# Graph layer: normalise, gather, mean by destination, dense layers, residual add

A Trainium2 kernel in raw Bass, and a series of changes to it. Each change is traced through the code, then its result is given.

Five instruction streams, one per engine block, are ordered only by semaphores. A prologue normalises node rows chunk by chunk: VectorE takes the statistics and scales the first rows, ScalarE scales the rest into `hval`, and the result is split into two fp16 halves in `pair` and stored to `h_table`. The first ten edge groups gather raw rows of `x` and normalise them on the way, while later groups gather from `h_table` through four slots of `idx_slot` and `msgs`. TensorE multiplies each group by one-hot destination matrices into PSUM, VectorE adds the result into the sliding window `sums`, and each block of 256 nodes then takes its mean and passes through the dense layers and the residual. If the destinations do not fit the window, `general` sends every engine through a second pass over all blocks.

## The inputs

The reference program's inputs, by name, type and shape:

~~~text
x: float32 [12500, 128]
src: int32 [200000]
dst: int32 [200000]
L0_gnn_Wg: float32 [128, 128]
L0_gnn_Ws: float32 [128, 128]
L0_gnn_bg: float32 [128]
L0_gnn_W1: float32 [128, 512]
L0_gnn_b1: float32 [512]
L0_gnn_W2: float32 [512, 512]
L0_gnn_b2: float32 [512]
L0_gnn_W3: float32 [512, 128]
L0_gnn_b3: float32 [128]
~~~

## The kernel

This version passes the check below.

~~~python
from contextlib import ExitStack
import numpy as np
import concourse.bass as bass
from concourse import mybir
ALU = mybir.AluOpType
ACT = mybir.ActivationFunctionType
AX = mybir.AxisListType
F32 = mybir.dt.float32
F16 = mybir.dt.float16
I32 = mybir.dt.int32
P = 128
ROWS = 16
DVE_ROWS = 3
GT = 8
GPI = 4
AHEAD = 2
RAWG = 10
OWN = 4
BLK = 256
SPAN = 1024
SCALE = 1024.0
EPS = 1e-5
def at(eng, sem, value):
    if not isinstance(value, int) or value > 0:
        eng.wait_ge(sem, value)
def wait_alone(eng, sem, value, passed):
    eng.wait_ge(sem, value)
    eng.sem_inc(passed)
def gnn_program(nc, x, src, dst, Wg, Ws, bg, W1, b1, W2, b2, W3, b3, out):
    N, D = x.shape
    E = src.shape[0]
    H = W1.shape[1]
    HC = H // P
    NT = BLK // P
    TILES = -(-E // P)
    GROUPS = -(-TILES // GT)
    TURNS = -(-(GROUPS + AHEAD) // GPI)
    BLOCKS = -(-N // BLK)
    CHUNK = P * ROWS
    CHUNKS = N // CHUNK
    REST = N - CHUNKS * CHUNK
    RP, RR = REST // 2, 2
    TC = CHUNKS + 1
    IC = -(-TILES // P)
    FULLQ = (E // P) - (IC - 1) * P
    ODD = E % P
    TB = -(-IC // 4)
    RAWT = RAWG * GT
    assert D == P and TURNS == BLOCKS + 1 and REST and REST % 2 == 0 and ODD and TILES > RAWT + GPI * GT
    assert IC * P >= (GROUPS + 1) * GT
    assert RAWG == 3 * GPI - AHEAD and AHEAD % 2 == 0 and REST <= 2 * P and CHUNKS >= 3
    def tiles_in(g):
        return min(GT, TILES - g * GT) if isinstance(g, int) else GT
    def group(u, r):
        g = GPI * u + r - AHEAD
        return None if isinstance(g, int) and not 0 <= g < GROUPS else g
    with ExitStack() as ctx:
        def sb(name, shape, dt):
            return ctx.enter_context(nc.sbuf_tensor(name, shape, dt))
        def sem(name):
            return ctx.enter_context(nc.semaphore(name))
        table = nc.dram_tensor("h_table", (N, 2 * D), F16, kind="Internal").ap()
        wg = sb("wg", [P, D], F32)
        ws = sb("ws", [P, D], F32)
        w1 = sb("w1", [P, H], F32)
        w2 = sb("w2", [P, HC, H], F32)
        w3 = sb("w3", [P, HC, D], F32)
        bgc = sb("bgc", [P, 1], F32)
        b1c = sb("b1c", [P, HC], F32)
        b2c = sb("b2c", [P, HC], F32)
        b3r = sb("b3r", [1, D], F32)
        ident = sb("ident", [P, P], F32)
        ident16 = sb("ident16", [P, P], F16)
        iota = sb("iota", [P, BLK], F32)
        ones32 = sb("ones32", [1, P], F32)
        ones16 = sb("ones16", [P, P], F16)
        eps = sb("eps", [P, 1], F32)
        dense = sb("dense", [P, (2 * HC + 5) * BLK + NT * D], F32)
        msgs = sb("msgs", [P, GPI, GT, 2 * D], F16)
        stage = dense[:, 0:2 * IC * P].bitcast(I32).rearrange("p (k c e) -> p k c e", k=2, c=IC)
        stagef = msgs[:].rearrange("p r j d -> p (r j d)").bitcast(F32)[:, 0:2 * IC * P].rearrange(
            "p (k c e) -> p k c e", k=2, c=IC)
        raw_idx = sb("raw_idx", [P, RAWG, GT], I32)
        raw_dst = sb("raw_dst", [P, RAWG, GT], I32)
        idx_all = sb("idx_all", [P, IC * P], I32)
        dst_all = sb("dst_all", [P, IC * P], F32)
        rel_all = sb("rel_all", [P, GROUPS * GT], F32)
        base_all = sb("base_all", [P, GROUPS], F32)
        origin = sb("origin", [P, GPI * TURNS], F32)
        offset = sb("offset", [P, GROUPS], F32)
        offset_row = sb("offset_row", [1, GROUPS], I32)
        idx_slot = sb("idx_slot", [P, GPI, GT], I32)
        excess = sb("excess", [P, 4], F32)
        worst = sb("worst", [P, 1], F32)
        verdict = sb("verdict", [1, 1], F32)
        general = sb("general", [1, 1], I32)
        xin = sb("xin", [P, CHUNKS * ROWS + RR, D], F32)
        raw = sb("raw", [P, OWN, GT, D], F32)
        hval = sb("hval", [P, 2, ROWS, D], F32)
        pair = sb("pair", [P, 2, ROWS, 2 * D], F16)
        stats = sb("stats", [P, 2, ROWS, 6], F32)
        moments = sb("moments", [P, 2, ROWS, 2], F32)
        sdev = sb("sdev", [P, 2, ROWS], F32)
        scale = sb("scale", [P, 2, ROWS], F32)
        shift = sb("shift", [P, 2, ROWS], F32)
        onehot = sb("onehot", [P, 2, GT, P], F16)
        sums = sb("sums", [P, 2, SPAN], F32)
        tblk = sb("tblk", [P, NT, 2 * D], F16)
        xblk = sb("xblk", [P, NT, D], F32)
        tlast = pair[:, 0, 0:NT]
        xlast = hval[:, 0, 0:NT]
        h2T = dense[:, 0:HC * BLK].rearrange("p (c n) -> p c n", c=HC)
        h3T = dense[:, HC * BLK:2 * HC * BLK].rearrange("p (c n) -> p c n", c=HC)
        hownT, count, share, meanT, h1T = (dense[:, (2 * HC + k) * BLK:(2 * HC + k + 1) * BLK] for k in range(5))
        oblk = dense[:, (2 * HC + 5) * BLK:].rearrange("p (t d) -> p t d", t=NT)
        banks = ctx.enter_context(nc.psum_tensor("banks", [P, 8, 512], F32))
        seg_ps = [banks[:, b, 0:2 * P].rearrange("p (k w) -> p k w", k=2) for b in range(2)]
        own_ps = banks[:, 3, BLK:2 * BLK]
        out_ps = banks[:, 2, 0:BLK].rearrange("p (t d) -> p t d", t=NT)
        l1_ps = banks[:, 3, 0:BLK]
        l2_ps = [banks[:, 4 + c // 2, (c % 2) * BLK:(c % 2 + 1) * BLK] for c in range(HC)]
        l3_ps = [banks[:, 6 + c // 2, (c % 2) * BLK:(c % 2 + 1) * BLK] for c in range(HC)]
        turn_ps = [banks[:, b, :] for b in (4, 5, 6, 7, 0, 1, 2, 3)]
        excess_ps = banks[0:1, 5, 0:P]
        base_ps = banks[:, 4, 0:GROUPS]
        gen_sum_ps = banks[:, 0, 0:BLK]
        gen_count_ps = banks[:, 1, 0:BLK]
        weights_in = sem("weights_in")
        raw_idx_in = sem("raw_idx_in")
        raw_dst_in = sem("raw_dst_in")
        src_in = sem("src_in")
        dst_in = sem("dst_in")
        stage_padded = sem("stage_padded")
        stage_cast = sem("stage_cast")
        ident_zero = sem("ident_zero")
        ident_ready = sem("ident_ready")
        iota_ready = sem("iota_ready")
        consts_ready = sem("consts_ready")
        turned = sem("turned")
        idx_turned = sem("idx_turned")
        dst_turned = sem("dst_turned")
        dst_ready = sem("dst_ready")
        base_spread = sem("base_spread")
        base_ready = sem("base_ready")
        rel_ready = sem("rel_ready")
        offset_ready = sem("offset_ready")
        excess_part = sem("excess_part")
        worst_ready = sem("worst_ready")
        excess_turned = sem("excess_turned")
        verdict_ready = sem("verdict_ready")
        general_ready = sem("general_ready")
        x_in = [sem(f"x_in{s}") for s in range(TC)]
        raw_in = [sem(f"raw_in{s}") for s in range(RAWG)]
        stats_done = sem("stats_done")
        moments_done = sem("moments_done")
        sdev_ready = sem("sdev_ready")
        scale_done = sem("scale_done")
        shift_ready = sem("shift_ready")
        scaled = sem("scaled")
        dve_scaled = sem("dve_scaled")
        high_ready = sem("high_ready")
        pair_ready = sem("pair_ready")
        table_in = [sem(f"table_in{s}") for s in range(2)]
        sums_clear = sem("sums_clear")
        idx_ready = sem("idx_ready")
        issuing = sem("issuing")
        dve_passed = sem("dve_passed")
        gathered = [sem(f"gathered{s}") for s in range(GPI)]
        onehot_ready = sem("onehot_ready")
        seg_done = sem("seg_done")
        added = sem("added")
        moved = sem("moved")
        xblk_in = sem("xblk_in")
        tblk_in = sem("tblk_in")
        xlast_in = sem("xlast_in")
        tlast_in = sem("tlast_in")
        own_turned = sem("own_turned")
        hownT_ready = sem("hownT_ready")
        count_ready = sem("count_ready")
        share_ready = sem("share_ready")
        mean_ready = sem("mean_ready")
        l1_done = sem("l1_done")
        h1_ready = sem("h1_ready")
        l2_done = sem("l2_done")
        h2_ready = sem("h2_ready")
        l3_done = sem("l3_done")
        h3_ready = sem("h3_ready")
        l4_done = sem("l4_done")
        oblk_ready = sem("oblk_ready")
        out_in = sem("out_in")
        gen_idx_ready = sem("gen_idx_ready")
        gen_gathered = sem("gen_gathered")
        gen_onehot = sem("gen_onehot")
        gen_seg = sem("gen_seg")
        gen_moved = sem("gen_moved")
        x_chunk = x[0:CHUNKS * CHUNK, :].rearrange("(c p r) d -> c p r d", p=P, r=ROWS)
        t_chunk = table[0:CHUNKS * CHUNK, :].rearrange("(c p r) d -> c p r d", p=P, r=ROWS)
        x_rest = x[CHUNKS * CHUNK:N, :].rearrange("(p r) d -> p r d", r=RR)
        t_rest = table[CHUNKS * CHUNK:N, :].rearrange("(p r) d -> p r d", r=RR)
        def raw_rows(g):
            return raw[:, g] if g < OWN else xin[:, (g - OWN) * GT:(g - OWN + 1) * GT]
        def chunk_rows(c):
            if c < CHUNKS:
                return P, ROWS, xin[:, c * ROWS:(c + 1) * ROWS]
            if c == CHUNKS:
                return RP, RR, xin[:, CHUNKS * ROWS:CHUNKS * ROWS + RR]
            return P, GT, raw_rows(c - TC)
        def dve_rows(c):
            return max(1, DVE_ROWS * chunk_rows(c)[1] // ROWS)
        def table_whole(eng):
            for s in range(2):
                eng.wait_ge(table_in[s], 16 * ((TC + 1 - s) // 2))
        def over_turns(eng, step):
            for u in range(3):
                step(u, u - 2 if u >= 2 else None)
            with eng.Fori(3, TURNS - 1) as u:
                step(u, u - 2)
            step(TURNS - 1, TURNS - 3)
        def over_blocks(eng, step):
            step(0, 0)
            with eng.Fori(1, BLOCKS - 1) as m:
                step(m, m)
            step(BLOCKS - 1, BLOCKS - 1)
        def again_over_blocks(eng, step):
            with eng.Fori(0, BLOCKS - 1) as m:
                step(m, m + BLOCKS)
            step(BLOCKS - 1, 2 * BLOCKS - 1)
        def over_all_tiles(eng, m, step):
            step(0, m * TILES + 1)
            with eng.Fori(1, TILES - 1) as t:
                step(t, m * TILES + t + 1)
            step(TILES - 1, (m + 1) * TILES)
        def is_general(eng):
            eng.wait_ge(general_ready, 1)
            return eng.value_load(general[0:1, 0:1], min_val=0, max_val=1) > 0
        def block_rows(m):
            if isinstance(m, int) and m == BLOCKS - 1:
                left = N - m * BLK
                return [(t, min(P, left - t * P)) for t in range(NT) if left > t * P]
            return None
        def is_last(k):
            return isinstance(k, int) and k == BLOCKS - 1
        block = ctx.enter_context(nc.Block())
        @block.sync
        def _(sp):
            sp.dma_start(raw_idx[:], src[0:RAWT * P].rearrange("(g p j) -> p g j", p=P, j=GT)
                         ).then_inc(raw_idx_in, 16)
            for c in range(CHUNKS):
                sp.dma_start(xin[:, c * ROWS:(c + 1) * ROWS], x_chunk[c]).then_inc(x_in[c], 16)
            sp.dma_start(xin[0:RP, CHUNKS * ROWS:CHUNKS * ROWS + RR], x_rest).then_inc(x_in[CHUNKS], 16)
            for to, frm in ((wg[:], Wg), (ws[:], Ws), (w1[:], W1),
                            (w2[:], W2.rearrange("(k p) n -> p k n", p=P)),
                            (w3[:], W3.rearrange("(k p) n -> p k n", p=P)),
                            (bgc[:], bg.rearrange("(p o) -> p o", o=1)),
                            (b1c[:], b1.rearrange("(c p) -> p c", p=P)),
                            (b2c[:], b2.rearrange("(c p) -> p c", p=P)),
                            (b3r[:], b3.rearrange("(o d) -> o d", o=1))):
                sp.dma_start(to, frm, allow_slow_non_contiguous=frm is not W1).then_inc(weights_in, 16)
            for c in range(TC):
                s = c % 2
                p, rows, _held = chunk_rows(c)
                sp.wait_ge(pair_ready, c + 1)
                sp.dma_start(t_chunk[c] if c < CHUNKS else t_rest, pair[0:p, s, 0:rows]).then_inc(table_in[s], 16)
            def parts_of(m):
                parts = block_rows(m) or [(0, BLK)]
                return [(t, n, 16 * NT // len(parts)) for t, n in parts]
            def rows(dram, m, t, n):
                if n == BLK:
                    return dram[bass.ds(m * BLK, BLK), :].rearrange("(t p) d -> p t d", t=NT)
                return dram[m * BLK + t * P:m * BLK + t * P + n, :]
            def held(buf, t, n):
                return buf[:] if n == BLK else buf[0:n, t]
            def load_block(m, tbuf, tsem, xbuf, xsem):
                for t, n, inc in parts_of(m):
                    sp.dma_start(held(tbuf, t, n), rows(table, m, t, n)).then_inc(tsem, inc)
                for t, n, inc in parts_of(m):
                    sp.dma_start(held(xbuf, t, n), rows(x, m, t, n)).then_inc(xsem, inc)
            def store_block(m, k):
                sp.wait_ge(oblk_ready, k + 1)
                for t, n, inc in parts_of(m):
                    sp.dma_start(rows(out, m, t, n), held(oblk, t, n)).then_inc(out_in, inc)
            def dense_io(m, k):
                at(sp, oblk_ready, k)
                load_block(m, tblk, tblk_in, xblk, xblk_in)
                store_block(m, k)
            table_whole(sp)
            dense_io(0, 0)
            with sp.Fori(1, BLOCKS - 2) as m:
                dense_io(m, m)
            sp.wait_ge(oblk_ready, BLOCKS - 2)
            load_block(BLOCKS - 2, tblk, tblk_in, xblk, xblk_in)
            load_block(BLOCKS - 1, tlast, tlast_in, xlast, xlast_in)
            store_block(BLOCKS - 2, BLOCKS - 2)
            store_block(BLOCKS - 1, BLOCKS - 1)
            again = is_general(sp)
            sp.wait_ge(out_in, 16 * NT * BLOCKS)
            with sp.If(again):
                sp.sem_inc(tblk_in, 16 * NT)
                sp.sem_inc(xblk_in, 16 * NT)
                again_over_blocks(sp, dense_io)
                sp.wait_ge(out_in, 2 * 16 * NT * BLOCKS)
        @block.gpsimd
        def _(pool):
            nc.gpsimd.memset(ident[:], 0.0).then_inc(ident_zero, 1)
            pool.wait_ge(ident_zero, 1)
            nc.gpsimd.affine_select(out=ident[:], in_=ident[:], compare_op=ALU.not_equal, fill=1.0, base=0,
                                    pattern=[[-1, P]], channel_multiplier=1).then_inc(ident_ready, 1)
            nc.gpsimd.iota(iota[:], pattern=[[1, BLK]], base=0, channel_multiplier=0,
                           allow_small_or_imprecise_dtypes=True).then_inc(iota_ready, 1)
            pool.wait_ge(ident_ready, 1)
            nc.gpsimd.tensor_copy(ident16[:], ident[:]).then_inc(ident_ready, 1)
            nc.gpsimd.iota(origin[:], pattern=[[BLK, TURNS], [0, GPI]], base=-BLK, channel_multiplier=0,
                           allow_small_or_imprecise_dtypes=True).then_inc(iota_ready, 1)
            pool.wait_ge(raw_idx_in, 16)
            for g in range(RAWG):
                if g >= OWN:
                    for by in (scaled, dve_scaled):
                        pool.wait_ge(by, (g - OWN) * GT // ROWS + 1)
                for j in range(GT):
                    nc.gpsimd.indirect_dma_start(
                        out=raw_rows(g)[:, j, :], out_offset=None, in_=x,
                        in_offset=bass.IndirectOffsetOnAxis(ap=raw_idx[:, g, j:j + 1], axis=0),
                    ).then_inc(raw_in[g], 16)
            table_whole(pool)
            pool.wait_ge(turned, 2 * TB)
            def gather_step(u, m):
                for r in range(GPI):
                    g = group(u, r)
                    if g is None or isinstance(g, int) and g < RAWG:
                        continue
                    wait_alone(pool, idx_ready, g - RAWG + 1, issuing)
                    for j in range(tiles_in(g)):
                        nc.gpsimd.indirect_dma_start(
                            out=msgs[:, r, j, :], out_offset=None, in_=table,
                            in_offset=bass.IndirectOffsetOnAxis(ap=idx_slot[:, r, j:j + 1], axis=0),
                        ).then_inc(gathered[r], 16)
            over_turns(pool, gather_step)
            with pool.If(is_general(pool)):
                def gather_tile(t, n):
                    wait_alone(pool, gen_idx_ready, n, issuing)
                    nc.gpsimd.indirect_dma_start(
                        out=msgs[:, 0, 0, :], out_offset=None, in_=table,
                        in_offset=bass.IndirectOffsetOnAxis(ap=idx_slot[:, 0, 0:1], axis=0),
                    ).then_inc(gen_gathered, 16)
                with pool.Fori(0, BLOCKS) as m:
                    over_all_tiles(pool, m, gather_tile)
        @block.tensor
        def _(pe):
            pe.wait_ge(ident_ready, 1)
            for b in range(2 * TB):
                k, c0 = b // TB, b % TB * 4
                pe.wait_ge(stage_cast, k + 1)
                for c in range(c0, min(c0 + 4, IC)):
                    mm = nc.tensor.transpose(turn_ps[b][:, (c - c0) * P:(c - c0 + 1) * P],
                                             stagef[:, k, c, :], ident[:])
                mm.then_inc(turned, 1)
            pe.wait_ge(idx_turned, TB)
            pe.wait_ge(dst_ready, 1)
            pe.wait_ge(consts_ready, 1)
            nc.tensor.matmul(base_ps, ones32[:], dst_all[0:1, 0:GROUPS * GT:GT],
                             start=True, stop=True).then_inc(base_spread, 1)
            def segment(u, r):
                g = group(u, r)
                if g is None:
                    return
                b = r % 2
                n = tiles_in(g)
                if isinstance(g, int) and g < RAWG:
                    rows = pair[:, (TC + g) % 2]
                    arrived, count_in = pair_ready, TC + g + 1
                else:
                    rows = msgs[:, r]
                    arrived, count_in = gathered[r], 16 * GT * (u - 3) + 16 * n
                at(pe, added, g - 1)
                pe.wait_ge(onehot_ready, g + 1)
                pe.wait_ge(arrived, count_in)
                for j in range(n):
                    for half in range(2):
                        nc.tensor.matmul(seg_ps[b][:, 0], rows[:, j, half * D:(half + 1) * D],
                                         onehot[:, b, j, :], start=(j == 0 and half == 0),
                                         stop=(j == n - 1 and half == 1))
                for j in range(n):
                    mm = nc.tensor.matmul(seg_ps[b][:, 1], ones16[:], onehot[:, b, j, :],
                                          start=(j == 0), stop=(j == n - 1))
                mm.then_inc(seg_done, 1)
            def turn_own(k):
                if is_last(k):
                    pe.wait_ge(tlast_in, 16 * NT)
                else:
                    pe.wait_ge(tblk_in, 16 * NT * (k + 1))
                at(pe, h1_ready, k)
                tbuf = tlast if is_last(k) else tblk[:]
                for t in range(NT):
                    for half in range(2):
                        mm = nc.tensor.matmul(own_ps[:, t * P:(t + 1) * P], tbuf[:, t, half * D:(half + 1) * D],
                                              ident16[:], start=(half == 0), stop=(half == 1))
                mm.then_inc(own_turned, 1)
            def layer1(k):
                pe.wait_ge(hownT_ready, k + 1)
                nc.tensor.matmul(l1_ps, ws[:], hownT[:], start=True, stop=False)
                pe.wait_ge(mean_ready, k + 1)
                nc.tensor.matmul(l1_ps, wg[:], meanT[:], start=False, stop=True).then_inc(l1_done, 1)
            def layer2(k):
                pe.wait_ge(h1_ready, k + 1)
                for c in range(HC):
                    mm = nc.tensor.matmul(l2_ps[c], w1[:, c * P:(c + 1) * P], h1T[:], start=True, stop=True)
                    if c % 2:
                        mm.then_inc(l2_done, 1)
            def layer3(k):
                pe.wait_ge(h2_ready, HC * (k + 1))
                for c in range(HC):
                    for q in range(HC):
                        mm = nc.tensor.matmul(l3_ps[c], w2[:, q, c * P:(c + 1) * P], h2T[:, q],
                                              start=(q == 0), stop=(q == HC - 1))
                    if c % 2:
                        mm.then_inc(l3_done, 1)
            def layer4(k):
                at(pe, oblk_ready, k)
                for t in range(NT):
                    nc.tensor.matmul(out_ps[:, t], ones32[:], b3r[:], start=True, stop=False)
                    if t == 0:
                        pe.wait_ge(h3_ready, HC * (k + 1))
                    for q in range(HC):
                        mm = nc.tensor.matmul(out_ps[:, t], h3T[:, q, t * P:(t + 1) * P], w3[:, q],
                                              start=False, stop=(q == HC - 1))
                mm.then_inc(l4_done, 1)
            def general_sums(m):
                def sum_tile(t, n):
                    first = isinstance(t, int) and t == 0
                    last = isinstance(t, int) and t == TILES - 1
                    pe.wait_ge(gen_gathered, 16 * n)
                    pe.wait_ge(gen_onehot, n)
                    to_nodes = onehot[:, 0, 0:NT, :].rearrange("p t w -> p (t w)")
                    for half in range(2):
                        nc.tensor.matmul(gen_sum_ps, msgs[:, 0, 0, half * D:(half + 1) * D], to_nodes,
                                         start=(first and half == 0), stop=(last and half == 1))
                    nc.tensor.matmul(gen_count_ps, ones16[:], to_nodes, start=first, stop=last
                                     ).then_inc(gen_seg, 1)
                over_all_tiles(pe, m, sum_tile)
            def dense_block(m, k):
                turn_own(k)
                layer1(k)
                layer2(k)
                layer3(k)
                layer4(k)
            def step(u, m):
                early = m is not None and not (isinstance(u, int) and u == 2)
                if early:
                    turn_own(m)
                    layer1(m)
                    layer2(m)
                    layer3(m)
                    if not is_last(m + 1):
                        layer4(m)
                for r in range(GPI):
                    segment(u, r)
                if m is not None and (not early or is_last(m + 1)):
                    if not early:
                        turn_own(m)
                        layer1(m)
                        layer2(m)
                        layer3(m)
                    layer4(m)
                if isinstance(u, int) and u == 1:
                    pe.wait_ge(weights_in, 16 * 9)
                    pe.wait_ge(worst_ready, 1)
                    nc.tensor.matmul(excess_ps, worst[:], ident[:], start=True, stop=True
                                     ).then_inc(excess_turned, 1)
                    pe.wait_ge(general_ready, 1)
            pe.wait_ge(dst_turned, TB)
            pe.wait_ge(ident_ready, 2)
            over_turns(pe, step)
            dense_block(BLOCKS - 1, BLOCKS - 1)
            with pe.If(is_general(pe)):
                with pe.Fori(0, BLOCKS - 1) as m:
                    general_sums(m)
                    dense_block(m, m + BLOCKS)
                general_sums(BLOCKS - 1)
                dense_block(BLOCKS - 1, 2 * BLOCKS - 1)
        @block.scalar
        def _(act):
            act.dma_start(raw_dst[:], dst[0:RAWT * P].rearrange("(g p j) -> p g j", p=P, j=GT)
                          ).then_inc(raw_dst_in, 16)
            for k, (a, s) in enumerate(((src, src_in), (dst, dst_in))):
                act.dma_start(stage[:, k, 0:IC - 1, :],
                              a[0:(IC - 1) * P * P].rearrange("(c q e) -> q c e", q=P, e=P)).then_inc(s, 16)
                act.wait_ge(stage_padded, k + 1)
                act.dma_start(stage[0:FULLQ, k, IC - 1, :],
                              a[(IC - 1) * P * P:E - ODD].rearrange("(q e) -> q e", e=P)).then_inc(s, 16)
                act.dma_start(stage[FULLQ:FULLQ + 1, k, IC - 1, 0:ODD],
                              a[E - ODD:E].rearrange("(q e) -> q e", q=1)).then_inc(s, 16)
            def norm_sdev(c):
                s = c % 2
                p, rows, _held = chunk_rows(c)
                act.wait_ge(moments_done, c + 1)
                nc.scalar.activation(sdev[0:p, s, 0:rows], moments[0:p, s, 0:rows, 1], ACT.Sqrt,
                                     bias=eps[0:p, 0:1], scale=1 / SCALE ** 2).then_inc(sdev_ready, 1)
            def norm_scale(c):
                s = c % 2
                p, rows, held = chunk_rows(c)
                at(act, pair_ready, c - 1)
                act.wait_ge(shift_ready, c + 1)
                for r in range(dve_rows(c), rows):
                    ins = nc.scalar.activation(hval[0:p, s, r], held[0:p, r], ACT.Relu,
                                               bias=shift[0:p, s, r:r + 1], scale=scale[0:p, s, r:r + 1])
                ins.then_inc(scaled, 1)
                act.wait_ge(scaled, c + 1)
                act.wait_ge(dve_scaled, c + 1)
                if c - 2 >= TC:
                    act.wait_ge(seg_done, c - 2 - TC + 1)
                elif c >= 2:
                    act.wait_ge(table_in[s], 16 * (c // 2))
                nc.scalar.activation(pair[0:p, s, 0:rows, 0:D], hval[0:p, s, 0:rows], ACT.Relu
                                     ).then_inc(high_ready, 1)
            def cast_stage():
                for k, s in enumerate((src_in, dst_in)):
                    act.wait_ge(s, 48)
                    nc.scalar.copy(stagef[:, k], stage[:, k]).then_inc(stage_cast, 1)
            def take_dst():
                for q in range(TB):
                    n = min(4, IC - 4 * q)
                    act.wait_ge(turned, TB + q + 1)
                    nc.scalar.copy(dst_all[:, 4 * q * P:(4 * q + n) * P], turn_ps[TB + q][:, 0:n * P]
                                   ).then_inc(dst_turned, 1)
                act.wait_ge(dst_turned, TB)
                act.wait_ge(raw_dst_in, 16)
                nc.scalar.copy(dst_all[:, 0:RAWT], raw_dst[:].rearrange("p g j -> p (g j)")).then_inc(dst_ready, 1)
            def take_base():
                act.wait_ge(base_spread, 1)
                nc.scalar.copy(base_all[:], base_ps).then_inc(base_ready, 1)
            act.wait_ge(consts_ready, 1)
            norm_sdev(0)
            for c in range(TC + RAWG):
                if c + 1 < TC + RAWG:
                    norm_sdev(c + 1)
                norm_scale(c)
                if c == 1:
                    cast_stage()
                if c == TC - 3:
                    take_dst()
                if c == TC - 2:
                    take_base()
            act.wait_ge(weights_in, 16 * 9)
            def dense_block(m, k):
                act.wait_ge(own_turned, k + 1)
                nc.scalar.mul(hownT[:], own_ps, 1 / SCALE).then_inc(hownT_ready, 1)
                act.wait_ge(l1_done, k + 1)
                nc.scalar.activation(h1T[:], l1_ps, ACT.Relu, bias=bgc[:, 0:1]).then_inc(h1_ready, 1)
                for c in range(HC):
                    if c % 2 == 0:
                        act.wait_ge(l2_done, HC // 2 * k + c // 2 + 1)
                    nc.scalar.activation(h2T[:, c], l2_ps[c], ACT.Tanh, bias=b1c[:, c:c + 1]
                                         ).then_inc(h2_ready, 1)
                for c in range(HC):
                    if c % 2 == 0:
                        act.wait_ge(l3_done, HC // 2 * k + c // 2 + 1)
                    nc.scalar.activation(h3T[:, c], l3_ps[c], ACT.Tanh, bias=b2c[:, c:c + 1]
                                         ).then_inc(h3_ready, 1)
            over_blocks(act, dense_block)
            with act.If(is_general(act)):
                again_over_blocks(act, dense_block)
        @block.vector
        def _(dve):
            nc.vector.memset(stage[:, 0, IC - 1, :], 0).then_inc(stage_padded, 1)
            nc.vector.memset(stage[:, 1, IC - 1, :], N).then_inc(stage_padded, 1)
            nc.vector.memset(eps[:], EPS / SCALE ** 2)
            nc.vector.memset(ones32[:], 1.0)
            nc.vector.memset(ones16[:], 1.0).then_inc(consts_ready, 1)
            nc.vector.memset(sums[:], 0.0).then_inc(sums_clear, 1)
            def norm_stats(c):
                s = c % 2
                p, rows, held = chunk_rows(c)
                if c < TC:
                    dve.wait_ge(x_in[c], 16)
                else:
                    dve.wait_ge(raw_in[c - TC], 16 * GT)
                for r in range(rows):
                    ins = nc.vector.bn_stats(stats[0:p, s, r], held[0:p, r])
                ins.then_inc(stats_done, 1)
                dve.wait_ge(stats_done, c + 1)
                for r in range(rows):
                    ins = nc.vector.bn_aggr(moments[0:p, s, r], stats[0:p, s, r])
                ins.then_inc(moments_done, 1)
            def norm_shift(c):
                s = c % 2
                p, rows, held = chunk_rows(c)
                dve.wait_ge(sdev_ready, c + 1)
                nc.vector.reciprocal(scale[0:p, s, 0:rows], sdev[0:p, s, 0:rows]).then_inc(scale_done, 1)
                dve.wait_ge(scale_done, c + 1)
                nc.vector.scalar_tensor_tensor(out=shift[0:p, s, 0:rows], in0=moments[0:p, s, 0:rows, 0],
                                               scalar=-1.0, in1=scale[0:p, s, 0:rows],
                                               op0=ALU.mult, op1=ALU.mult).then_inc(shift_ready, 1)
                dve.wait_ge(shift_ready, c + 1)
                for r in range(dve_rows(c)):
                    ins = nc.vector.tensor_scalar(hval[0:p, s, r], held[0:p, r], scale[0:p, s, r:r + 1],
                                                  shift[0:p, s, r:r + 1], ALU.mult, ALU.add)
                ins.then_inc(dve_scaled, 1)
            def norm_low(c):
                s = c % 2
                p, rows, _held = chunk_rows(c)
                dve.wait_ge(high_ready, c + 1)
                nc.vector.scalar_tensor_tensor(out=pair[0:p, s, 0:rows, D:2 * D], in0=hval[0:p, s, 0:rows],
                                               scalar=0.0, in1=pair[0:p, s, 0:rows, 0:D],
                                               op0=ALU.max, op1=ALU.subtract).then_inc(pair_ready, 1)
            def take_idx():
                for q in range(TB):
                    lo = 4 * q * P
                    hi = min(lo + 4 * P, IC * P)
                    dve.wait_ge(turned, q + 1)
                    nc.vector.tensor_copy(idx_all[:, lo:hi], turn_ps[q][:, 0:hi - lo]).then_inc(idx_turned, 1)
                dve.wait_ge(idx_turned, TB)
                dve.wait_ge(raw_idx_in, 16)
                nc.vector.tensor_copy(idx_all[:, 0:RAWT], raw_idx[:].rearrange("p g j -> p (g j)"))
                for g in range(RAWG, RAWG + GPI - 1):
                    nc.vector.tensor_copy(idx_slot[:, (g + AHEAD) % GPI], idx_all[:, g * GT:(g + 1) * GT]
                                          ).then_inc(idx_ready, 1)
            def take_rel():
                dve.wait_ge(base_ready, 1)
                dve.wait_ge(iota_ready, 2)
                nc.vector.tensor_tensor(rel_all[:].rearrange("p (g j) -> p g j", j=GT),
                                        dst_all[:, 0:GROUPS * GT].rearrange("p (g j) -> p g j", j=GT),
                                        base_all[:].unsqueeze(2).to_broadcast([P, GROUPS, GT]),
                                        ALU.subtract).then_inc(rel_ready, 1)
                nc.vector.tensor_tensor(offset[:], base_all[:], origin[:, AHEAD:AHEAD + GROUPS],
                                        ALU.subtract).then_inc(rel_ready, 1)
                dve.wait_ge(rel_ready, 2)
                nc.vector.tensor_scalar(offset_row[:], offset[0:1, :], 0.0, float(SPAN - P), ALU.max, ALU.min
                                        ).then_inc(offset_ready, 1)
                dve.wait_ge(offset_ready, 1)
            def judge():
                nc.vector.tensor_reduce(excess[:, 0:1], rel_all[:], AX.X, ALU.max).then_inc(excess_part, 1)
                nc.vector.tensor_reduce(excess[:, 1:2], rel_all[:], AX.X, ALU.min).then_inc(excess_part, 1)
                nc.vector.tensor_reduce(excess[:, 2:3], offset[:], AX.X, ALU.max).then_inc(excess_part, 1)
                nc.vector.tensor_reduce(excess[:, 3:4], offset[:], AX.X, ALU.min).then_inc(excess_part, 1)
                dve.wait_ge(excess_part, 4)
                nc.vector.tensor_scalar(excess[:, 0:1], excess[:, 0:1], 1.0 - P, None, ALU.add
                                        ).then_inc(excess_part, 1)
                nc.vector.tensor_scalar(excess[:, 2:3], excess[:, 2:3], float(P - SPAN), None, ALU.add
                                        ).then_inc(excess_part, 1)
                nc.vector.tensor_scalar(excess[:, 1::2], excess[:, 1::2], -1.0, None, ALU.mult
                                        ).then_inc(excess_part, 1)
                dve.wait_ge(excess_part, 7)
                nc.vector.tensor_reduce(worst[:], excess[:], AX.X, ALU.max).then_inc(worst_ready, 1)
            def settle():
                dve.wait_ge(excess_turned, 1)
                nc.vector.tensor_reduce(verdict[:], excess_ps, AX.X, ALU.max).then_inc(verdict_ready, 1)
                dve.wait_ge(verdict_ready, 1)
                nc.vector.tensor_scalar(general[:], verdict[:], 0.0, None, ALU.is_gt).then_inc(general_ready, 1)
            def make_onehot(g, b):
                nc.vector.tensor_tensor(onehot[:, b], iota[:, 0:P].unsqueeze(1).to_broadcast([P, GT, P]),
                                        rel_all[:, bass.ds(g * GT, GT)].unsqueeze(2).to_broadcast([P, GT, P]),
                                        ALU.is_equal).then_inc(onehot_ready, 1)
            def add_sums(g, b):
                first = dve.value_load(offset_row[0:1, bass.ds(g, 1)], min_val=0, max_val=SPAN - P)
                at(dve, added, g)
                dve.wait_ge(seg_done, g + 1)
                window = sums[:, :, bass.ds(first, P)]
                nc.vector.tensor_tensor(window, seg_ps[b], window, ALU.add).then_inc(added, 1)
            def fill_idx(g, r):
                nc.vector.tensor_copy(idx_slot[:, r], idx_all[:, bass.ds(g * GT, GT)]).then_inc(idx_ready, 1)
            def move_on(u):
                if not isinstance(u, int) or u > 1:
                    dve.wait_ge(mean_ready, u - 1)
                parts = SPAN // BLK
                for c in range(parts - 1):
                    nc.vector.tensor_copy(sums[:, :, c * BLK:(c + 1) * BLK], sums[:, :, (c + 1) * BLK:(c + 2) * BLK]
                                          ).then_inc(moved, 1)
                    dve.wait_ge(moved, parts * (u - 1) + c + 1)
                nc.vector.memset(sums[:, :, (parts - 1) * BLK:], 0.0).then_inc(moved, 1)
                wait_alone(dve, moved, parts * u, dve_passed)
            def mean(k, total, number):
                nc.vector.tensor_scalar(count[:], number, 1.0, SCALE, ALU.max, ALU.mult).then_inc(count_ready, 1)
                dve.wait_ge(count_ready, k + 1)
                nc.vector.reciprocal(share[:], count[:]).then_inc(share_ready, 1)
                dve.wait_ge(share_ready, k + 1)
                nc.vector.tensor_tensor(meanT[:], total, share[:], ALU.mult).then_inc(mean_ready, 1)
            def residual(k):
                if is_last(k):
                    dve.wait_ge(xlast_in, 16 * NT)
                else:
                    dve.wait_ge(xblk_in, 16 * NT * (k + 1))
                dve.wait_ge(l4_done, k + 1)
                at(dve, out_in, 16 * NT * k)
                nc.vector.tensor_tensor(oblk[:], out_ps, xlast if is_last(k) else xblk[:], ALU.add
                                        ).then_inc(oblk_ready, 1)
            def step(u, m):
                for r in range(GPI):
                    g = group(u, r)
                    if g is None:
                        continue
                    static = isinstance(g, int)
                    if not static or g > 0:
                        add_sums(g - 1, (r - 1) % 2)
                    if r == 0:
                        dve.wait_ge(added, g)
                        if m is not None:
                            mean(m, sums[:, 0, 0:BLK], sums[:, 1, 0:BLK])
                    if static and g == 0:
                        make_onehot(0, 0)
                    if not static or g + 1 < GROUPS:
                        make_onehot(g + 1, (r + 1) % 2)
                    if not static or RAWG <= g and g + GPI - 1 < GROUPS:
                        fill_idx(g + GPI - 1, (r + GPI - 1) % GPI)
                    if static and g + 1 < RAWG:
                        if g + 3 < RAWG:
                            norm_stats(TC + g + 3)
                        if g + 2 < RAWG:
                            norm_shift(TC + g + 2)
                        norm_low(TC + g + 1)
                    if r == 0:
                        move_on(u)
                    if r == 2 and m is not None:
                        residual(m)
                if isinstance(u, int) and u == 1:
                    settle()
            norm_stats(0)
            for c in range(TC):
                norm_stats(c + 1)
                norm_shift(c)
                if c:
                    norm_low(c - 1)
                if c == TC - 3:
                    take_idx()
            norm_stats(TC + 1)
            norm_shift(TC)
            norm_low(TC - 1)
            take_rel()
            norm_stats(TC + 2)
            norm_shift(TC + 1)
            norm_low(TC)
            dve.wait_ge(sums_clear, 1)
            judge()
            over_turns(dve, step)
            add_sums(GROUPS - 1, (GROUPS - 1) % 2)
            dve.wait_ge(added, GROUPS)
            dve.wait_ge(l1_done, BLOCKS - 1)
            mean(BLOCKS - 1, sums[:, 0, 0:BLK], sums[:, 1, 0:BLK])
            residual(BLOCKS - 2)
            residual(BLOCKS - 1)
            with dve.If(is_general(dve)):
                def spread_tile(t, n):
                    nc.vector.tensor_copy(idx_slot[:, 0, 0:1], idx_all[:, bass.ds(t, 1)]).then_inc(gen_idx_ready, 1)
                    nc.vector.tensor_scalar(onehot[:, 0, 0:NT, :].rearrange("p t w -> p (t w)"), iota[:],
                                            dst_all[:, bass.ds(t, 1)], None, ALU.is_equal
                                            ).then_inc(gen_onehot, 1)
                    wait_alone(dve, gen_seg, n, dve_passed)
                def general_block(m, k):
                    over_all_tiles(dve, m, spread_tile)
                    mean(k, gen_sum_ps, gen_count_ps)
                    dve.wait_ge(gen_onehot, (m + 1) * TILES)
                    nc.vector.tensor_scalar(dst_all[:], dst_all[:], float(BLK), None, ALU.subtract
                                            ).then_inc(gen_moved, 1)
                    dve.wait_ge(gen_moved, m + 1)
                    residual(k)
                again_over_blocks(dve, general_block)
_INS = ['x', 'src', 'dst', 'L0_gnn_Wg', 'L0_gnn_Ws', 'L0_gnn_bg', 'L0_gnn_W1', 'L0_gnn_b1',
        'L0_gnn_W2', 'L0_gnn_b2', 'L0_gnn_W3', 'L0_gnn_b3']
def kernel(**inputs):
    import concourse.bacc as _bacc
    from concourse.bass_utils import run_bass_kernel_spmd as _run
    nc = _bacc.Bacc("TRN2", target_bir_lowering=False, num_devices=1)
    arrays, args = {}, []
    for name in _INS:
        a = np.ascontiguousarray(inputs[name])
        arrays[f"in_{name}_dram"] = a
        args.append(nc.dram_tensor(f"in_{name}_dram", a.shape, mybir.dt.from_np(a.dtype), kind="ExternalInput").ap())
    args.append(nc.dram_tensor("out_0_dram", tuple(inputs['x'].shape), F32, kind="ExternalOutput").ap())
    gnn_program(nc, *args)
    r = _run(nc, [arrays], core_ids=[0])
    return r.results[0]["out_0_dram"]
~~~

## The check

Each version is built for the chip and then run in the instruction-level simulator with its race detector on. The run must end, and the outputs must be finite and agree with the reference within bounds. A version can fail by a data race (a PSUM bank conflict among them), a semaphore race, a deadlock, NaN or inf, wrong values, a read of memory that it has not written, or a refusal by the build. The simulator fills memory that was never written with NaN and refuses most reads of bytes that still belong to an earlier tile.

## Change 1, to the kernel above

~~~diff
--- before.py
+++ after.py
@@ -611,7 +611,7 @@
                 dve.wait_ge(idx_turned, TB)
                 dve.wait_ge(raw_idx_in, 16)
                 nc.vector.tensor_copy(idx_all[:, 0:RAWT], raw_idx[:].rearrange("p g j -> p (g j)"))
-                for g in range(RAWG, RAWG + GPI - 1):
+                for g in range(RAWG, RAWG + GPI):
                     nc.vector.tensor_copy(idx_slot[:, (g + AHEAD) % GPI], idx_all[:, g * GT:(g + 1) * GT]
                                           ).then_inc(idx_ready, 1)
             def take_rel():
@@ -699,7 +699,7 @@
                         make_onehot(0, 0)
                     if not static or g + 1 < GROUPS:
                         make_onehot(g + 1, (r + 1) % 2)
-                    if not static or RAWG <= g and g + GPI - 1 < GROUPS:
+                    if not static or RAWG < g and g + GPI - 1 < GROUPS:
                         fill_idx(g + GPI - 1, (r + GPI - 1) % GPI)
                     if static and g + 1 < RAWG:
                         if g + 3 < RAWG:
~~~

The change has `take_idx` fill `idx_slot` for four groups instead of three, and narrows the static condition for `fill_idx` in the vector `step` from `RAWG <= g` to `RAWG < g`. Two things are to be checked: whether each group from `RAWG` on is copied into `idx_slot` exactly once, and whether `idx_ready` reaching `g - RAWG + 1` in `gather_step` means that group `g`'s indices are in place.

Group `g` uses slot `(g + AHEAD) % GPI`. The loop `for g in range(RAWG, RAWG + GPI):` copies groups 10 to 13 into slots 0 to 3. `over_turns` runs turns 0 to 2 and the last with Python integers, the turns between with a loop register. At turn 3, `r == 0`, `g` is 10 but not static, so `not static` passes whatever the narrowed clause says, and `fill_idx` copies group 13 into slot 3 again.

Just before that copy, `add_sums(g - 1, (r - 1) % 2)` waits `seg_done` for group 9, whose rows come from `pair`; that wait covers no gather from `table`. Pool needs `idx_ready` at 13 - 10 + 1 = 4 for group 13, and `take_idx` alone supplies 4. Its gathers can be reading slot 3 while VectorE writes it. The bytes written are equal, yet the write is unordered.

The count also fails: the repeated copy makes `idx_ready` 5, releasing group 14 one copy before slot 0 receives it. That release comes from the repeated copy, so the slot 3 write is met first.

Verdict: it fails with a data race.

Result: the version failed with a data race.

~~~text
RaceCondition: Single-core race (core 0)
WRITE(idx_slot) without proper synchronization with prior op READ(idx_slot) that updates gathered3 to 16, but this WRITE only waited on gathered3 >= 0.
Prior Instruction I-540 :  PL DMACopy out=[dt.float16@msgs_set+6144:[[8192, 128], [1, 256]]] in=[dt.float16@h_table_set:[[256, 12500], [1, 256]], dt.int32@idx_slot_set+24:[[32, 128], [1, 1]], R[Pool_last_index_538]] queue=qPoolDynamic mode=Copy oob_is_err=True cce_op=AluOpType.bypass single_packet=False ant_dge_precooked=False  update:S[gathered3]+=16
Current Instruction I-2756 : DVE TensorCopy out=[dt.int32@idx_slot_set+24:[[32, 128], [1, 8]]] in=[dt.int32@idx_all_set:R[DVE_tmp_2763][[1664, 128], [1, 8]]]  update:S[idx_ready]++1
~~~

## Change 2, to the kernel above

~~~diff
--- before.py
+++ after.py
@@ -314,8 +314,7 @@
             pool.wait_ge(raw_idx_in, 16)
             for g in range(RAWG):
                 if g >= OWN:
-                    for by in (scaled, dve_scaled):
-                        pool.wait_ge(by, (g - OWN) * GT // ROWS + 1)
+                    pool.wait_ge(scaled, 2 * ((g - OWN) * GT // ROWS + 1))
                 for j in range(GT):
                     nc.gpsimd.indirect_dma_start(
                         out=raw_rows(g)[:, j, :], out_offset=None, in_=x,
~~~

The change replaces the pool engine's two waits, on `scaled` and `dve_scaled`, before a raw gather into `xin` with one wait on `scaled` at twice the count. Two things are to be checked: whether `scaled` always reaches the doubled count without needing a gather that stands behind the wait, and whether that count implies that both engines have finished reading the `xin` rows to be overwritten.

ScalarE adds one to `scaled` per chunk. For `g` from 4 to 9 the doubled counts are 2, 2, 4, 4, 6, 6, so the largest needs chunks 0 to 5. `CHUNKS >= 3` makes `TC` at least 4, so chunk 5 is a node chunk or a raw group no higher than 1. Before scaling it, ScalarE passes `norm_sdev(6)` and VectorE `norm_stats(6)`, a node chunk or a raw group no higher than 2. Groups 0 to 3 go into `raw` and are issued ahead of the first such wait, so every wait can be met.

Groups 4 and 5 overwrite chunk 0 of `xin`, 6 and 7 chunk 1, 8 and 9 chunk 2. For chunk k the count is 2k + 2, which is ScalarE's increment for chunk 2k + 1. ScalarE reaches that chunk only after `act.wait_ge(scaled, c + 1)` and `act.wait_ge(dve_scaled, c + 1)` with c = 2k. The first closes its own reads of chunk k; the second closes VectorE's scaling reads, whose `bn_stats` reads were closed earlier by `dve.wait_ge(stats_done, c + 1)`. Both readers are finished before the gather writes.

Verdict: it passes the check.

Result: the version passed the check.

## Change 3, to the kernel above

~~~diff
--- before.py
+++ after.py
@@ -489,6 +489,15 @@
                               a[(IC - 1) * P * P:E - ODD].rearrange("(q e) -> q e", e=P)).then_inc(s, 16)
                 act.dma_start(stage[FULLQ:FULLQ + 1, k, IC - 1, 0:ODD],
                               a[E - ODD:E].rearrange("(q e) -> q e", q=1)).then_inc(s, 16)
+            def load_weights():
+                for to, frm in ((wg[:], Wg), (ws[:], Ws), (w1[:], W1),
+                                (w2[:], W2.rearrange("(k p) n -> p k n", p=P)),
+                                (w3[:], W3.rearrange("(k p) n -> p k n", p=P)),
+                                (bgc[:], bg.rearrange("(p o) -> p o", o=1)),
+                                (b1c[:], b1.rearrange("(c p) -> p c", p=P)),
+                                (b2c[:], b2.rearrange("(c p) -> p c", p=P)),
+                                (b3r[:], b3.rearrange("(o d) -> o d", o=1))):
+                    act.dma_start(to, frm, allow_slow_non_contiguous=frm is not W1).then_inc(weights_in, 16)
             def norm_sdev(c):
                 s = c % 2
                 p, rows, _held = chunk_rows(c)
@@ -500,18 +509,16 @@
                 p, rows, held = chunk_rows(c)
                 at(act, pair_ready, c - 1)
                 act.wait_ge(shift_ready, c + 1)
-                for r in range(dve_rows(c), rows):
+                for r in range(rows):
                     ins = nc.scalar.activation(hval[0:p, s, r], held[0:p, r], ACT.Relu,
                                                bias=shift[0:p, s, r:r + 1], scale=scale[0:p, s, r:r + 1])
                 ins.then_inc(scaled, 1)
                 act.wait_ge(scaled, c + 1)
-                act.wait_ge(dve_scaled, c + 1)
                 if c - 2 >= TC:
                     act.wait_ge(seg_done, c - 2 - TC + 1)
                 elif c >= 2:
                     act.wait_ge(table_in[s], 16 * (c // 2))
-                nc.scalar.activation(pair[0:p, s, 0:rows, 0:D], hval[0:p, s, 0:rows], ACT.Relu
-                                     ).then_inc(high_ready, 1)
+                nc.scalar.copy(pair[0:p, s, 0:rows, 0:D], hval[0:p, s, 0:rows]).then_inc(high_ready, 1)
             def cast_stage():
                 for k, s in enumerate((src_in, dst_in)):
                     act.wait_ge(s, 48)
~~~

The change defines `load_weights` in the scalar block, makes `norm_scale` scale every row, drops its wait on `dve_scaled`, and writes the high half of `pair` with a copy instead of a Relu. Two things are to be checked: whether each row of `hval` has one ordered writer before `pair` is formed from it, and whether `weights_in` reaches `16 * 9` only when all nine weights have landed.

For a 16-row chunk `dve_rows(c)` is 3. In `norm_shift` VectorE raises `shift_ready`, waits for it, then writes rows 0 to 2 of `hval[0:p, s, r]` with `tensor_scalar`. ScalarE's `for r in range(rows):` now writes rows 0 to 15 of the same half after `act.wait_ge(shift_ready, c + 1)`. At chunk 0 one increment of `shift_ready` releases both engines, and the Trainium skill's architecture page states that engines run in parallel and synchronise only through semaphores. Row 0 of `hval` thus has two unordered writers, VectorE without the Relu and ScalarE with it.

The copy into `pair`, no longer behind `dve_scaled`, also reads rows that VectorE may be writing. ScalarE's write of row 0 stands ahead of it in the stream, so the two writes collide first.

SP's loop issues nine weight loads of 16 each, 144 in all, and no load gives more than its 16, so `16 * 9` means all have landed. `load_weights` is a definition that emits instructions only when called; that place holds. `hval` decides.

Verdict: it fails with a data race.

Result: the version failed with a data race.

~~~text
RaceCondition: Single-core race (core 0)
WRITE(hval) without proper synchronization with prior op WRITE(hval) which is DVE instruction #73, but this WRITE is only synchronized with DVE instructions through #72.
Prior Instruction I-2035 : DVE TensorScalarPtr wait:S[shift_ready]>=1 out=[dt.float32@hval_set:[[4096, 128], [1, 128]]] in=[dt.float32@xin_set:[[12544, 128], [1, 128]], dt.float32@scale_set:[[32, 128], [1, 1]], dt.float32@shift_set:[[32, 128], [1, 1]]] op0=AluOpType.mult reverse0=False op1=AluOpType.add reverse1=False apply_transpose=False is_tensor_scalar_addr=False is_scalar_tensor_tensor=False is_tensor_tensor_scan=False negate_second_output=False 
[cut]
~~~

## Change 4, to the kernel above

This one passes the check and is taken as given; a later change starts from it.

~~~diff
--- before.py
+++ after.py
@@ -699,7 +699,7 @@
                         make_onehot(0, 0)
                     if not static or g + 1 < GROUPS:
                         make_onehot(g + 1, (r + 1) % 2)
-                    if not static or RAWG <= g and g + GPI - 1 < GROUPS:
+                    if not static or RAWG < g and g + GPI - 1 < GROUPS:
                         fill_idx(g + GPI - 1, (r + GPI - 1) % GPI)
                     if static and g + 1 < RAWG:
                         if g + 3 < RAWG:
~~~

## Change 5, on top of change 4

~~~diff
--- before.py
+++ after.py
@@ -708,11 +708,14 @@
                             norm_shift(TC + g + 2)
                         norm_low(TC + g + 1)
                     if r == 0:
+                        dve.wait_ge(added, g)
+                        if m is not None:
+                            mean(m, sums[:, 0, 0:BLK], sums[:, 1, 0:BLK])
                         move_on(u)
-                    if r == 2 and m is not None:
-                        residual(m)
                 if isinstance(u, int) and u == 1:
                     settle()
+                if m is not None:
+                    residual(m)
             norm_stats(0)
             for c in range(TC):
                 norm_stats(c + 1)
@@ -724,6 +727,7 @@
             norm_stats(TC + 1)
             norm_shift(TC)
             norm_low(TC - 1)
+            nc.vector.memset(sums[:], 0.0).then_inc(sums_clear, 1)
             take_rel()
             norm_stats(TC + 2)
             norm_shift(TC + 1)
@@ -733,9 +737,7 @@
             over_turns(dve, step)
             add_sums(GROUPS - 1, (GROUPS - 1) % 2)
             dve.wait_ge(added, GROUPS)
-            dve.wait_ge(l1_done, BLOCKS - 1)
             mean(BLOCKS - 1, sums[:, 0, 0:BLK], sums[:, 1, 0:BLK])
-            residual(BLOCKS - 2)
             residual(BLOCKS - 1)
             with dve.If(is_general(dve)):
                 def spread_tile(t, n):
~~~

The change adds a `mean` call before `move_on`, moves `residual(m)` to the end of `step`, adds a `memset` of `sums`, and drops the final `l1_done` wait and `residual(BLOCKS - 2)`. Two things are to be checked: whether `sums_clear` at 1 covers every clearing of `sums`, and whether `mean_ready` reaching `k + 1` means that block `k`'s `meanT` is final.

The first `memset` of `sums` raises `sums_clear` to 1, the added one to 2, and `dve.wait_ge(sums_clear, 1)` counts only the first. After the added clear, `take_rel` issues two subtractions and waits `rel_ready` at 2, all ahead of any `add_sums`. `rel_ready` is raised by VectorE instructions issued after the added clear, so that wait also covers the clear, and this place closes.

`step` in the version it starts from already calls `mean` at `r == 0`; the added lines call it again with the same `m`. At turn 2, `m` is 0. The first call raises `count_ready` to 1. The second rewrites `count`, raising it to 2, but its `dve.wait_ge(count_ready, k + 1)` asks for 1, already there. `nc.vector.reciprocal(share[:], count[:])` follows that write unsynchronised.

For block 0 a stale `count` holds equal values. For block 1 the first call asks for 2, already met, so a stale `count` is block 0's. `mean_ready` also reaches 2 on block 0 and could release `layer1(1)` early, but that increment comes after the reciprocal.

Verdict: it fails with a data race.

Result: the version failed with a data race.

~~~text
RaceCondition: Single-core race (core 0)
READ(dense) without proper synchronization with prior op WRITE(dense) which is DVE instruction #481, but this READ is only synchronized with DVE instructions through #478.
Prior Instruction I-2636 : DVE TensorScalarPtr wait:S[added]>=6 out=[dt.float32@dense_set+2304:[[3584, 128], [1, 256]]] in=[dt.float32@sums_set+1024:[[2048, 128], [1, 256]], 1, 1024] op0=AluOpType.max reverse0=False op1=AluOpType.mult reverse1=False apply_transpose=False is_tensor_scalar_addr=False is_scalar_tensor_tensor=False is_tensor_tensor_scan=False negate_second_output=False  update:S[count_ready]++1
Current Instruction I-2638 : DVE Reciprocal wait:S[count_ready]>=1 out=[dt.float32@dense_set+2560:[[3584, 128], [1, 256]]] in=[dt.float32@dense_set+2304:[[3584, 128], [1, 256]]]  update:S[share_ready]++1
~~~

## Change 6, on top of change 2

~~~diff
--- before.py
+++ after.py
@@ -157,7 +157,6 @@
         scale_done = sem("scale_done")
         shift_ready = sem("shift_ready")
         scaled = sem("scaled")
-        dve_scaled = sem("dve_scaled")
         high_ready = sem("high_ready")
         pair_ready = sem("pair_ready")
         table_in = [sem(f"table_in{s}") for s in range(2)]
@@ -503,8 +502,7 @@
                     ins = nc.scalar.activation(hval[0:p, s, r], held[0:p, r], ACT.Relu,
                                                bias=shift[0:p, s, r:r + 1], scale=scale[0:p, s, r:r + 1])
                 ins.then_inc(scaled, 1)
-                act.wait_ge(scaled, c + 1)
-                act.wait_ge(dve_scaled, c + 1)
+                act.wait_ge(scaled, 2 * (c + 1))
                 if c - 2 >= TC:
                     act.wait_ge(seg_done, c - 2 - TC + 1)
                 elif c >= 2:
@@ -593,7 +591,7 @@
                 for r in range(dve_rows(c)):
                     ins = nc.vector.tensor_scalar(hval[0:p, s, r], held[0:p, r], scale[0:p, s, r:r + 1],
                                                   shift[0:p, s, r:r + 1], ALU.mult, ALU.add)
-                ins.then_inc(dve_scaled, 1)
+                ins.then_inc(scaled, 1)
             def norm_low(c):
                 s = c % 2
                 p, rows, _held = chunk_rows(c)
@@ -610,7 +608,7 @@
                 dve.wait_ge(idx_turned, TB)
                 dve.wait_ge(raw_idx_in, 16)
                 nc.vector.tensor_copy(idx_all[:, 0:RAWT], raw_idx[:].rearrange("p g j -> p (g j)"))
-                for g in range(RAWG, RAWG + GPI - 1):
+                for g in range(RAWG, RAWG + GPI):
                     nc.vector.tensor_copy(idx_slot[:, (g + AHEAD) % GPI], idx_all[:, g * GT:(g + 1) * GT]
                                           ).then_inc(idx_ready, 1)
             def take_rel():
@@ -698,7 +696,7 @@
                         make_onehot(0, 0)
                     if not static or g + 1 < GROUPS:
                         make_onehot(g + 1, (r + 1) % 2)
-                    if not static or RAWG <= g and g + GPI - 1 < GROUPS:
+                    if not static or RAWG < g and g + GPI - 1 < GROUPS:
                         fill_idx(g + GPI - 1, (r + GPI - 1) % GPI)
                     if static and g + 1 < RAWG:
                         if g + 3 < RAWG:
~~~

The change merges `dve_scaled` into `scaled`, has `norm_scale` wait for `2 * (c + 1)`, and adds one group's index copy to `take_idx` with a narrower `fill_idx` condition. Two things are to be checked: whether `scaled` at `2 * (c + 1)` means both engines have written chunk `c` of `hval`, and whether `idx_ready` counts each group from `RAWG` on once.

`scaled` is now raised by ScalarE's last activation of a chunk and by VectorE's last `tensor_scalar` in `norm_shift`. ScalarE issues `norm_sdev(0)`, `norm_sdev(1)`, `norm_scale(0)`. VectorE issues `norm_shift(0)`, `norm_stats(2)`, `norm_shift(1)`, and only then `norm_low(0)`, its first wait on `high_ready`. `norm_shift(1)` needs `sdev_ready` at 2, which ScalarE supplies ahead of `norm_scale(0)`.

So VectorE's increment for chunk 1 is not ordered after `act.wait_ge(scaled, 2 * (c + 1))` at c = 0. The 2 can be chunk 0 from both engines, or VectorE's chunks 0 and 1 while ScalarE is still on chunk 0. In the second case Pool's wait for 2 passes too, and group 4's gather overwrites `xin` rows ScalarE is reading.

`take_idx` copies groups 10 to 13, making `idx_ready` 4. At turn 3 `g` is a loop value, so `not static` passes and group 13 is copied again, making 5, the count that group 14 waits for. That fault lies at turn 3; the ambiguous wait stands at chunk 0 and is met first.

Verdict: it fails with a semaphore race.

Result: the version failed with a semaphore race.

~~~text
SemaphoreRace: DVE (I-2044) increments semaphore 146:scaled from 2 to 3 and is not ordered after Activation (I-1531)'s wait for it >= 2, which can be met by Activation (I-1529) (incremented it to 2) and also by this update: on hardware the wait may pass after either.
~~~
